# A change to a kernel

A Trainium2 kernel in Tile. Each change is traced through the code before it is run; then its result is given, and at the end why.

## The inputs

From the reference program:

~~~python
kernel_name = 'mk_gnn_ffn_d1_gnn_r8_9b7e7c'
~~~

The reference program's inputs, by name, type and shape:

~~~text
x: float32 [1250, 768]
src: int32 [21250]
dst: int32 [21250]
L0_gnn_W1: float32 [1024, 768]
L0_gnn_att_src1: float32 [8, 128]
L0_gnn_att_dst1: float32 [8, 128]
L0_gnn_b1: float32 [1024]
L0_gnn_W2: float32 [768, 1024]
L0_gnn_att_src2: float32 [1, 768]
L0_gnn_att_dst2: float32 [1, 768]
L0_gnn_b2: float32 [768]
L0_ffn_fc1_w: float32 [384, 768]
L0_ffn_fc1_b: float32 [384]
L0_ffn_fc2_w: float32 [768, 384]
L0_ffn_fc2_b: float32 [768]
L0_ffn_gate_pair: float32 [6, 2, 768]
L0_ffn_atom_in_w: float32 [5, 384, 768]
L0_ffn_atom_in_b: float32 [5, 384]
L0_ffn_atom_out_w: float32 [5, 768, 384]
L0_ffn_atom_out_b: float32 [5, 768]
L0_ffn_balance_bias: float32 [6, 2]
~~~

## The kernel

This version passes the check below. Parts that the changes do not touch are left out, as marked.

~~~python
from contextlib import ExitStack
import numpy as np
import concourse.bacc as bacc
import concourse.bass as bass
import concourse.tile as tile
from concourse import mybir
from concourse._compat import with_exitstack
from concourse.bass_utils import run_bass_kernel_spmd
from concourse.masks import make_identity
F32 = mybir.dt.float32
BF16 = mybir.dt.bfloat16
F16 = mybir.dt.float16
I32 = mybir.dt.int32
U16 = mybir.dt.uint16
AF = mybir.ActivationFunctionType
OP = mybir.AluOpType
AX = mybir.AxisListType
N = 1250
D = 768
E = 21250
H1, C1 = 8, 128
F1 = H1 * C1
HID = 384
NCLS = 6
NATOM = 5
B = 125
NB = N // B
EC = E // B
KD = D // 128
KH = HID // 128
LN_EPS = 1e-5
DEN_EPS = 1e-16
SLOPE = 0.2
CPB = EC // NB
MARGIN = 2
HALF = 64
WINDOWS = (
    (-MARGIN, -(-CPB * HALF // B) + MARGIN), (CPB * HALF // B - MARGIN, CPB + MARGIN)
)
NW = N + 128 - B + 1
ABSENT = 1e30
# ... lines 42 to 67 left out
):
    nc = tc.nc
    def pool(name, bufs=1, space=None, stack=ctx):
        if space is None:
            return stack.enter_context(tc.tile_pool(name=name, bufs=bufs, reuse_waits="tile"))
        return stack.enter_context(tc.tile_pool(name=name, bufs=bufs, space=space))
    const = pool("const")
    big = pool("big")
    dram = pool("dram", space=bass.MemoryType.DRAM)
    psum = pool("psum", space=bass.MemoryType.PSUM)
    mm_pool = [None]
    def ps_mm(name):
        return mm_pool[0].tile([128, 512], F32, tag="mm", name=name)
    def ps_tr(name):
        return psum.tile([128, 512], F32, tag="tr", bufs=2, name=name)
    def load_rows(t, a, eng=None):
        eng = eng or nc.sync
        eng.dma_start(t[:112], a[:112])
        eng.dma_start(t[112:B], a[112:B])
    def store_rows(a, t, eng=None):
        eng = eng or nc.sync
        eng.dma_start(a[:112], t[:112])
        eng.dma_start(a[112:B], t[112:B])
    graph = ExitStack()
    gpool = pool("graph", stack=graph)
    early = ExitStack()
    ep = pool("early", stack=early)
    psum_a = pool("psum_a", bufs=3, space=bass.MemoryType.PSUM, stack=early)
    mm_pool[0] = psum_a
    def ps_count(name):
        return psum_a.tile([128, 3 * 512], F32, tag="count", bufs=1, name=name)
    src_i = ep.tile([B, EC], I32, name="src_i")
    dst_i = ep.tile([B, EC], I32, name="dst_i")
    nc.sync.dma_start(dst_i, dst)
    nc.sync.dma_start(src_i, src)
    first_i = ep.tile([B, NB, CPB], I32, name="first_i")
    last_i = ep.tile([B, NB, CPB], I32, name="last_i")
    def halves_of(r):
        return [
            2 * o + j for o in (-1, 0, 1) for j in range(2)
            if WINDOWS[j][0] <= r - CPB * o < WINDOWS[j][1]
        ]
    def start_of(half):
        return half // 2 * B + half % 2 * HALF
    for t, bounds in (
        (first_i, [start_of(halves_of(r)[0]) for r in range(CPB)]),
# ... lines 114 to 123 left out
    node_i = ep.tile([B, NW], I32, tag="full", bufs=1, name="node_i")
    nc.gpsimd.iota(node_i, pattern=[[1, NW]], base=0, channel_multiplier=0)
    absent = gpool.tile([B, NB, N], BF16, name="absent")
    ct = gpool.tile([B, NB, N], U16, name="ct")
    ones = ep.tile([B, 1], F32, name="ones")
    nc.vector.memset(ones, 1.0)
    big_pos = ep.tile([B, 1], F32, name="big_pos")
    nc.vector.memset(big_pos, ABSENT)
    ident = const.tile([128, 128], F32, name="ident")
    make_identity(nc, ident)
    x_in = {}
    def load_x(b):
        x_in[b] = ep.tile([B, D], F32, tag="x", bufs=2, name=f"x{b}")
        load_rows(x_in[b], x[b * B : (b + 1) * B])
    b1c = const.tile([128, H1], F32, name="b1c")
    nc.sync.dma_start(b1c, b1)
    att = ep.tile([128, H1, 2 * H1], F32, name="att")
    nc.sync.dma_start(att, att1.rearrange("p h t g -> p h (t g)"))
    load_x(0)
    load_x(1)
    src_f = ep.tile([B, EC], F32, name="src_f")
    dst_f = ep.tile([B, EC], F32, name="dst_f")
    outside = ep.tile([B, EC], F32, name="outside")
    n_i = ep.tile([1, 1], I32, name="n_i")
    with tc.high_priority():
        nc.vector.tensor_copy(dst_f, dst_i)
        below = ep.tile([B, EC], F32, name="below")
        n_out = ep.tile([B, 1], F32, name="n_out")
        nc.vector.tensor_tensor(below, dst_f, first_i.rearrange("p b c -> p (b c)"), OP.is_lt)
        nc.vector.tensor_tensor(outside, dst_f, last_i.rearrange("p b c -> p (b c)"), OP.is_ge)
        nc.vector.scalar_tensor_tensor(
            outside, outside, 1.0, below, op0=OP.mult, op1=OP.add, accum_out=n_out
        )
        n_p = ps_tr("n_out_p")
        nc.tensor.matmul(n_p[:1, :1], n_out, ones, start=True, stop=True)
        nc.vector.tensor_copy(n_i, n_p[:1, :1])
        n_val = nc.values_load(n_i[:1, :1], min_val=0, max_val=E)
    nc.vector.tensor_copy(src_f, src_i)
    node = ep.tile([B, NW], F16, name="node")
    nc.vector.tensor_copy(node, node_i)
    def one_hot(name, col, nodes, tag, bufs):
        t = ep.tile([B, nodes.shape[-1]], BF16, tag=tag, bufs=bufs, name=name)
        nc.vector.tensor_scalar(t, nodes, col, None, op0=OP.is_equal)
        return t
    hot = {}
    def hot_chunk(c):
        halves = [h + c // CPB * 2 for h in halves_of(c % CPB)]
        halves = [h for h in halves if 0 <= h < 2 * NB]
        of = one_hot(f"of{c}", src_f[:, c : c + 1], node[:, :N], "of", 11)
        n0 = start_of(halves[0])
        w = start_of(halves[-1]) + HALF - n0
        to = ep.tile([B, 3 * HALF], BF16, tag="to", bufs=12, name=f"to{c}")
        nc.vector.tensor_scalar(
            to[:, :w], node[:, n0 : n0 + w], dst_f[:, c : c + 1], None, op0=OP.is_equal
        )
        return of, to, n0
    def count_block(b):
        p = ps_count(f"count{b}")
        spans = [(max(0, CPB * b + lo), min(EC, CPB * b + hi)) for lo, hi in WINDOWS]
        for i in range(max(hi - lo for lo, hi in WINDOWS)):
            now = [(j, CPB * b + WINDOWS[j][0] + i) for j in range(2)]
            now = [(j, c) for j, c in now if spans[j][0] <= c < spans[j][1]]
            for _, c in now:
                if c not in hot:
                    hot[c] = hot_chunk(c)
            for c0 in range(0, N, 512):
                c1 = min(N, c0 + 512)
                for j, c in now:
                    of, to, n0 = hot[c]
                    o = start_of(2 * b + j) - n0
                    nc.tensor.matmul(
                        p[HALF * j : HALF * (j + 1), c0:c1], to[:, o : o + HALF], of[:, c0:c1],
                        start=(c == spans[j][0]), stop=(c == spans[j][1] - 1),
                    )
        use_count(p[:B, :N], b, f"w{b}")
    def use_count(c, b, name):
        full = ep.tile([B, N], F32, tag="full", bufs=1, name=f"full_{name}")
        act_copy(full, c)
        nc.scalar.activation(absent[:, b], full, AF.Relu, bias=big_pos, scale=-ABSENT)
        transpose_blocks(
            lambda g, m: ct[:, g : g + m, b * B : (b + 1) * B],
            lambda i: full[:, i * B : (i + 1) * B],
            NB, B, B, 4, f"ctp_{name}", act_copy,
        )
    def count_all():
        count = absent.bitcast(U16)
        nc.vector.memset(count, 0)
        with tc.For_i(0, EC, 1) as c:
            cols = ep.tile([B, 2], F32, name="cols")
            for i, t in enumerate((src_f, dst_f)):
                nc.vector.tensor_copy(cols[:, i : i + 1], t[:, bass.ds(c, 1)])
            of = one_hot("g_src", cols[:, 0:1], node[:, :N], "of", 11)
            to = one_hot("g_dst", cols[:, 1:2], node[:, :N], "of", 11)
            for b in range(NB):
                p = ps_count(f"g_count{b}")
                for c0 in range(0, N, 512):
                    c1 = min(N, c0 + 512)
                    nc.tensor.matmul(
                        p[:B, c0:c1], to[:, b * B : (b + 1) * B], of[:, c0:c1], start=True, stop=True
                    )
                nc.vector.tensor_tensor(count[:, b], p[:B, :N], count[:, b], OP.add)
        for b in range(NB):
            use_count(count[:, b], b, f"g{b}")
    def layernorm_stats(mv, t, sp, name):
        st = sp.tile([B, 2, 6], F32, tag="st", bufs=2, name=name)
        for i in range(2):
            nc.vector.bn_stats(st[:, i], t[:, i * 384 : (i + 1) * 384])
        nc.vector.bn_aggr(mv, st)
    def transpose_blocks(dst_of, src_of, n, rows, cols, per, name, evac):
        for g in range(0, n, per):
            m = min(per, n - g)
            p = ps_tr(f"{name}_{g}")
            pv = p[:cols, : m * rows].rearrange("p (c j) -> p c j", c=m)
            for i in range(m):
                nc.tensor.transpose(pv[:, i, :], src_of(g + i), ident[:rows, :rows])
            evac(dst_of(g, m), pv)
    def act_copy(o, i):
        nc.scalar.activation(o, i, AF.Copy)
    vt = [ps_mm(f"vt{g}") for g in range(2)]
    for h in range(H1):
        w1h = ep.tile([128, D], F32, tag="w1h", bufs=2, name=f"w1h{h}")
        nc.sync.dma_start(w1h, w1[h * C1 : (h + 1) * C1])
        for g in range(2):
            nc.tensor.matmul(
                vt[g][: 2 * H1, :384], att[:, h], w1h[:, g * 384 : (g + 1) * 384],
                start=(h == 0), stop=(h == H1 - 1),
            )
    vt_s = ep.tile([2 * H1, D], F32, tag="w1h", bufs=2, name="vt_s")
    for g in range(2):
        act_copy(vt_s[:, g * 384 : (g + 1) * 384], vt[g][: 2 * H1, :384])
    v = ep.tile([128, KD, 2 * H1], F32, name="v")
    transpose_blocks(
        lambda g, m: v[:, g : g + m, :], lambda i: vt_s[:, i * 128 : (i + 1) * 128],
        KD, 2 * H1, 128, KD, "vp", act_copy,
    )
    w1s = big.tile([128, KD, F1], F32, tag="w", name="w1s")
    for g in range(2):
        nc.sync.dma_start(
            w1s[:, :, g * 512 : (g + 1) * 512],
            w1t[:, g * 512 : (g + 1) * 512].rearrange("(k p) f -> p k f", p=128),
        )
    HW = NB * (C1 + 1)
    groups, h1v = [], []
    def new_group():
        t = big.tile([128, 4, HW], F32, tag="g", bufs=2, name=f"g{len(groups)}")
        groups.append(t)
        h1v.append(t[:B].rearrange("p h (b c) -> p h b c", c=C1 + 1))
        nc.gpsimd.memset(h1v[-1][:, :, :, C1 : C1 + 1], 1.0)
    rows4 = big.tile([128, 4, HW], F32, tag="g", bufs=2, name="rows4")
    new_group()
    a1 = const.tile([B, 2, H1, NB], F32, name="a1")
    xt = big.tile([128, KD, N], F32, tag="t", name="xt")
    def norm_block1(b):
        if b + 2 < NB:
            load_x(b + 2)
        xb = x_in.pop(b)
        mv = ep.tile([B, 2], F32, tag="mv", bufs=2, name=f"mv{b}")
        layernorm_stats(mv, xb, ep, f"st{b}")
        rstd = ep.tile([B, 1], F32, tag="rstd", bufs=2, name=f"rstd{b}")
        nc.vector.tensor_scalar(rstd, mv[:, 1:2], LN_EPS, None, op0=OP.add)
        nc.scalar.activation(rstd, rstd, AF.Sqrt)
        nc.vector.reciprocal(rstd, rstd)
        shift = ep.tile([B, 1], F32, tag="shift", bufs=2, name=f"shift{b}")
        nc.vector.scalar_tensor_tensor(shift, mv[:, 0:1], -1.0, rstd, op0=OP.mult, op1=OP.mult)
        nc.scalar.activation(xb, xb, AF.Identity, bias=shift, scale=rstd)
        c = slice(b * B, (b + 1) * B)
        transpose_blocks(
            lambda g, m: xt[:, g : g + m, c], lambda i: xb[:, i * 128 : (i + 1) * 128],
            KD, B, 128, 3, f"xtp{b}", act_copy,
        )
        p = ps_mm(f"a1p{b}")
        for k in range(KD):
            nc.tensor.matmul(
                p[:B, : 2 * H1], xt[:, k, c], v[:, k, :], start=(k == 0), stop=(k == KD - 1)
            )
        act_copy(a1[:, :, :, b], p[:B, : 2 * H1].rearrange("p (t h) -> p t h", t=2))
    def h1_block(g, b):
        p = ps_mm(f"h1p{b}_{g}")
        for k in range(KD):
            nc.tensor.matmul(
                p[:B], xt[:, k, b * B : (b + 1) * B], w1s[:, k, g * 512 : (g + 1) * 512],
                start=(k == 0), stop=(k == KD - 1),
            )
        act_copy(h1v[g][:, :, b, :C1], p[:B].rearrange("p (h c) -> p h c", h=4))
    for b in range(NB):
        norm_block1(b)
    def rows_to_dram(cols, n, name, sp):
        p = ps_tr(f"{name}_p")
        nc.tensor.transpose(p[:n, :B], cols, ident[:B, :B])
        s = sp.tile([80, B], F32, tag="rowst", bufs=2, name=f"{name}_s")
        nc.vector.tensor_copy(s[:n], p[:n, :B])
        d = dram.tile([n, B], F32, name=f"{name}_d")
        nc.sync.dma_start(d, s[:n])
        return d
    def low_high(a_s, shape, name):
        lo = const.tile(shape, F32, name=f"{name}_lo")
        nc.vector.tensor_scalar(lo, a_s, SLOPE, None, op0=OP.mult)
        hi = const.tile(shape, F32, name=f"{name}_hi")
        nc.vector.tensor_scalar(hi, a_s, 1.0 - SLOPE, None, op0=OP.mult)
        return lo, hi
    as1_d = rows_to_dram(a1[:, 0].rearrange("p h b -> p (h b)"), H1 * NB, "as1", ep)
    as1_lo, as1_hi = low_high(a1[:, 0], [B, H1, NB], "as1")
    class Head:
        pass
    def load_source_row(hd, sp, as_d, r0, name, row=None, bufs=2):
        hd.src_row = row
        if row is None:
            hd.src_row = sp.tile([B, N], F32, tag="src_row", bufs=bufs, name=f"srow_{name}")
        nc.sync.dma_start(
            hd.src_row, as_d[r0 : r0 + NB].rearrange("b p -> (b p)").partition_broadcast(B)
        )
        hd.top = sp.tile([B, NB], F32, tag=f"top_{name}", name=f"top_{name}")
    unused = gpool.tile([B, N], BF16, name="unused")
    def top_of_block(hd, b):
        nc.vector.tensor_tensor_reduce(
            out=unused, in0=hd.src_row, in1=absent[:, b], scale=1.0, scalar=-ABSENT,
            op0=OP.subtract, op1=OP.max, accum_out=hd.top[:, b : b + 1],
        )
    def load_destination_rows(hd, sp, a_dst, name, bufs):
        u = sp.tile([B, NB], F32, tag="u", bufs=2, name=f"u_{name}")
        nc.vector.tensor_add(u, hd.top, a_dst)
        nc.vector.scalar_tensor_tensor(u, u, SLOPE, u, op0=OP.mult, op1=OP.max)
        r = sp.tile([B, 2, NB], F32, tag="r", bufs=2, name=f"r_{name}")
        nc.vector.tensor_sub(r[:, 0], a_dst, u)
        nc.vector.scalar_tensor_tensor(r[:, 1], a_dst, SLOPE, u, op0=OP.mult, op1=OP.subtract)
        d = rows_to_dram(r.rearrange("p t b -> p (t b)"), 2 * NB, f"r_{name}", sp)
        hd.rows = sp.tile([B, 2, N], F32, tag="rows", bufs=bufs, name=f"rows_{name}")
        nc.sync.dma_start(
            hd.rows.rearrange("p t n -> p (t n)"), d.rearrange("b p -> (b p)").partition_broadcast(B)
        )
    def weights(o, hd, lo, hi, s, c0, c1):
        nc.vector.scalar_tensor_tensor(
            o, hd.rows[:, 0, c0:c1], hi, hd.rows[:, 1, c0:c1], op0=OP.add, op1=OP.max
        )
        nc.scalar.activation(o, o, AF.Exp, bias=lo, scale=1.0)
        nc.vector.scalar_tensor_tensor(o, o, 1.0, ct[:, s, c0:c1], op0=OP.min, op1=OP.mult)
    heads = [Head() for _ in range(H1)]
    for h in range(4):
        load_source_row(heads[h], gpool, as1_d, h * NB, f"h{h}", rows4[:B, h, :N])
    def first_tops(blocks, hs=range(4)):
        for b in blocks:
            for h in hs:
                top_of_block(heads[h], b)
    for b in range(NB):
        count_block(b)
        h1_block(0, b)
        if b < NB - 1:
            first_tops([b])
    with tc.If(n_val > 0):
        count_all()
        first_tops(range(NB - 1))
    early.close()
    mm_pool[0] = pool("psum_b", bufs=6, space=bass.MemoryType.PSUM)
    attn = ExitStack()
    ap = pool("attn", stack=attn)
    for h in range(2):
        first_tops([NB - 1], [h])
        load_destination_rows(heads[h], ap, a1[:, 1, h], f"h{h}", 2)
    first_tops([NB - 1], [2, 3])
    new_group()
    fill = [lambda b=b: h1_block(1, b) for b in range(NB)]
    for h in (4, 5):
        load_source_row(heads[h], ap, as1_d, h * NB, f"h{h}")
        for b in range(NB):
            top_of_block(heads[h], b)
    for _ in range(5):
        fill.pop(0)()
    tops = []
    for h in (6, 7):
        tops.append(lambda h=h: load_source_row(heads[h], ap, as1_d, h * NB, f"h{h}"))
        tops += [lambda h=h, b=b: top_of_block(heads[h], b) for b in range(NB)]
    PER = 3
    NG = -(-NB // PER)
    def finish_head(h, acc):
        rec = ap.tile([B, NB], F32, tag="rec", bufs=2, name=f"rec{h}")
        avs = []
        for g in range(NG):
            n = min(PER, NB - g * PER)
            avs.append(acc[g][:B, : n * (C1 + 1)].rearrange("p (j c) -> p j c", j=n))
            nc.vector.tensor_scalar(
                rec[:, g * PER : g * PER + n], avs[g][:, :, C1], DEN_EPS, None, op0=OP.add
            )
        nc.vector.reciprocal(rec, rec)
        for g in range(NG):
            n = min(PER, NB - g * PER)
            av = avs[g]
            on = ap.tile([B, PER, C1], F32, tag="on", bufs=3, name=f"on{h}_{g}")
            for j in range(n):
                d = g * PER + j
                nc.scalar.activation(on[:, j], av[:, j, :C1], AF.Copy, scale=rec[:, d : d + 1])
            p = ps_tr(f"h1tp{h}_{g}")
            for j in range(n):
# ... lines 416 to 420 left out
    att2c = const.tile([128, KD, 2], F32, name="att2c")
    nc.sync.dma_start(att2c, att2)
    v2 = const.tile([128, H1, 2], F32, name="v2")
    def fold_att2():
        w2n = big.tile([128, KD, F1], F32, tag="w", name="w2n")
# ... lines 426 to 436 left out
        v2_row = ap.tile([2, F1], F32, name="v2_row")
# ... lines 438 to 446 left out
    for h in range(H1):
        hd = heads[h]
        acc = [ps_mm(f"acc{h}_{g}") for g in range(NG)]
        for s in range(NB):
            pt = ap.tile([B, N], F32, tag="pt", bufs=3, name=f"pt{h}_{s}")
# ... lines 452 to 454 left out
            for d in range(NB):
                g, j = divmod(d, PER)
                nc.tensor.matmul(
                    acc[g][:B, j * (C1 + 1) : (j + 1) * (C1 + 1)],
                    pt[:, d * B : (d + 1) * B], h1v[h // 4][:, h % 4, s, :],
                    start=(s == 0 and j == 0), stop=(s == NB - 1), skip_group_check=True,
                )
            if s == 0 and todo is not None:
                finish_head(*todo)
            if fill and s == 4:
                fill.pop(0)()
                if len(fill) > 3 - h:
                    fill.pop(0)()
        if h + 2 < H1:
            load_destination_rows(heads[h + 2], ap, a1[:, 1, h + 2], f"h{h + 2}", 2)
        if h == 4:
            fold_att2()
        todo = h, acc
    finish_head(*todo)
    attn.close()
    second = ExitStack()
    sp = pool("second", stack=second)
    a2_row = sp.tile([2, N], F32, name="a2_row")
    spans = [(0, 3), (3, 6), (6, 8), (8, 10)]
    p = ps_mm("a2p")
    for h in range(H1):
        for j, (b0, b1) in enumerate(spans):
            nc.tensor.matmul(
                p[32 * j : 32 * j + 2, : (b1 - b0) * B], v2[:, h],
                groups[h // 4][:, h % 4, b0 * B : b1 * B], start=(h == 0), stop=(h == H1 - 1),
            )
    for j, (b0, b1) in enumerate(spans):
        nc.vector.tensor_copy(
            a2_row[:, b0 * B : b1 * B], p[32 * j : 32 * j + 2, : (b1 - b0) * B]
        )
    as2_d = dram.tile([NB, B], F32, name="as2_d")
    nc.sync.dma_start(as2_d.rearrange("b p -> (b p)"), a2_row[0:1].rearrange("o n -> (o n)"))
    a2 = const.tile([B, NB, 2], F32, name="a2")
    p = ps_tr("a2tp")
    for b in range(NB):
        nc.tensor.transpose(
            p[:B, 2 * b : 2 * b + 2], a2_row[:, b * B : (b + 1) * B], ident[:2, :2]
        )
    nc.vector.tensor_copy(a2, p[:B, : 2 * NB].rearrange("p (b t) -> p b t", t=2))
    as2_lo, as2_hi = low_high(a2[:, :, 0], [B, NB], "as2")
    hd = Head()
    load_source_row(hd, sp, as2_d, 0, "l2", bufs=1)
    for b in range(NB):
        top_of_block(hd, b)
    load_destination_rows(hd, sp, a2[:, :, 1], "l2", 1)
    b2r = sp.tile([B, D], F32, name="b2r")
    nc.sync.dma_start(b2r, b2.partition_broadcast(B))
    w2s = big.tile([128, H1, D], F32, tag="w", name="w2s")
    for g in range(2):
        nc.sync.dma_start(
            w2s[:, 4 * g : 4 * g + 4],
            w2t[g * 512 : (g + 1) * 512].rearrange("(k p) f -> p k f", p=128),
        )
    h2 = big.tile([B, NB, D + 1], F32, tag="t", name="h2")
    nc.gpsimd.memset(h2[:, :, D : D + 1], 1.0)
    pt2 = []
    def weights2(q):
        pt2.append(sp.tile([B, NB, 2 * B], F32, tag="pt2", bufs=3, name=f"pt2_{q}"))
        for s in range(NB):
            weights(
                pt2[q][:, s], hd, as2_lo[:, s : s + 1], as2_hi[:, s : s + 1], s,
                2 * q * B, 2 * (q + 1) * B,
            )
    for q in range(3):
        weights2(q)
    for b in range(NB):
        for g in range(2):
            p = ps_mm(f"h2p{b}_{g}")
            for h in range(H1):
                nc.tensor.matmul(
                    p[:B, :384], groups[h // 4][:, h % 4, b * B : (b + 1) * B],
                    w2s[:, h, g * 384 : (g + 1) * 384], start=(h == 0), stop=(h == H1 - 1),
                )
            act_copy(h2[:, b, g * 384 : (g + 1) * 384], p[:B, :384])
    wf = big.tile([128, KD * HID + KH * D], F32, tag="w", name="wf")
    wf1 = wf[:, : KD * HID].rearrange("p (k f) -> p k f", k=KD)
    wf2 = wf[:, KD * HID :].rearrange("p (k f) -> p k f", k=KH)
    nc.sync.dma_start(wf1, fc1t.rearrange("(k p) f -> p k f", p=128))
    nc.sync.dma_start(wf2, fc2t.rearrange("(k p) f -> p k f", p=128))
    x2h = [big.tile([B, NB // 2, D], F32, tag="g", bufs=2, name=f"x2_{i}") for i in range(2)]
    x2 = [x2h[d // (NB // 2)][:, d % (NB // 2)] for d in range(NB)]
    mv2 = const.tile([B, NB, 2], F32, name="mv2")
    rstd2 = const.tile([B, NB], F32, name="rstd2")
    for q in range(NB // 2):
        pt = pt2[q]
        for i in range(2):
            d = 2 * q + i
            xb = sp.tile([B, D], F32, tag="xb", bufs=2, name=f"xb{d}")
            load_rows(xb, x[d * B : (d + 1) * B])
            nc.gpsimd.tensor_add(xb, xb, b2r)
            acc = [ps_mm(f"acc2_{d}_{g}") for g in range(2)]
            for g, (c0, c1) in ((1, (384, D + 1)), (0, (0, 384))):
                for s in range(NB):
                    nc.tensor.matmul(
                        acc[g][:B, : c1 - c0], pt[:, s, i * B : (i + 1) * B], h2[:, s, c0:c1],
                        start=(s == 0), stop=(s == NB - 1),
                    )
            rec = sp.tile([B, 1], F32, tag="rec2", bufs=2, name=f"rec2_{d}")
            nc.vector.tensor_scalar(rec, acc[1][:B, 384:385], DEN_EPS, None, op0=OP.add)
            nc.vector.reciprocal(rec, rec)
            for g in (1, 0):
# ... lines 561 to 574 left out
    fc1c = fp.tile([128, KH], F32, name="fc1c")
    nc.sync.dma_start(fc1c, fc1b)
    fc2br = fp.tile([B, D], F32, name="fc2br")
    nc.sync.dma_start(fc2br, fc2b.partition_broadcast(B))
    gp = fp.tile([NCLS, 2, D], F32, name="gp")
    nc.sync.dma_start(gp, gate_pair)
    cb = fp.tile([NCLS, 2, D], F32, name="cb")
    nc.sync.dma_start(cb, cand_b)
    bal = fp.tile([NCLS, 2], F32, name="bal")
    nc.sync.dma_start(bal, balance)
    cls = fp.tile([NCLS, D], F32, name="cls")
    xt2 = [fp.tile([128, KD, 2, B], F32, tag="xt2", bufs=2, name=f"xt2_{q}") for q in range(NB // 2)]
    def norm_block(d):
        xn = fp.tile([B, D], F32, tag="xn", bufs=2, name=f"xn{d}")
        nc.vector.tensor_scalar(
            xn, x2[d], mv2[:, d, 0:1], rstd2[:, d : d + 1], op0=OP.subtract, op1=OP.mult
        )
        if d == 0:
            nc.vector.tensor_copy(cls, xn[:NCLS])
        transpose_blocks(
            lambda g, m: xt2[d // 2][:, g : g + m, d % 2, :], lambda i: xn[:, i * 128 : (i + 1) * 128],
            KD, B, 128, 3, f"xt2p{d}", lambda o, i: nc.vector.tensor_copy(o, i),
        )
    def ffn_block(q):
        gt = fp.tile([128, KH, 2, B], F32, tag="gt", bufs=2, name=f"gt{q}")
# ... lines 600 to 610 left out
        for i in range(2):
            d = 2 * q + i
            o = fp.tile([B, D], F32, tag="o", bufs=3, name=f"o{d}")
# ... lines 614 to 629 left out
    w_more = big.tile([128, 3, KD * HID], F32, tag="t", name="w_more")
    def load_atom(key, src_t, k):
        i = len(w_slots)
        if 4 <= i < 7:
            t = w_more[:, i - 4]
        else:
            t = fp.tile([128, KD * HID], F32, tag="w_atom", bufs=4, name=f"w_{key[0]}{key[1]}")
        v = t.rearrange("p (k f) -> p k f", k=k)
        nc.sync.dma_start(v, src_t.rearrange("(k p) f -> p k f", p=128))
        w_slots[key] = v
# ... lines 640 to 643 left out
    b_in = fp.tile([128, HID], F32, name="b_in")
    for a in range(4):
        nc.sync.dma_start(b_in[32 * a : 32 * a + 32], atom_in_b[a].partition_broadcast(32))
    b_in4 = fp.tile([32, HID], F32, name="b_in4")
# ... lines 648 to 650 left out
    cls_t = fp.tile([128, KD, 32], F32, name="cls_t")
# ... lines 652 to 656 left out
    sq = fp.tile([NCLS, 3], F32, name="sq")
    cls_out = fp.tile([NCLS, D], F32, name="cls_out")
# ... lines 659 to 666 left out
    gin = fp.tile([NCLS, D], F32, name="gin")
    nc.vector.tensor_scalar(gin, cls, sq[:, 2:3], None, op0=OP.mult)
    logit = fp.tile([NCLS, 2], F32, name="logit")
# ... lines 670 to 675 left out
    lmax = fp.tile([NCLS, 1], F32, name="lmax")
    nc.vector.tensor_reduce(lmax, logit, AX.X, OP.max)
    prob = fp.tile([NCLS, 2], F32, name="prob")
    nc.vector.tensor_scalar(prob, logit, lmax, None, op0=OP.subtract)
    nc.scalar.activation(prob, prob, AF.Exp)
    psm = fp.tile([NCLS, 1], F32, name="psm")
# ... lines 682 to 684 left out
    pick = fp.tile([NCLS, 2], F32, name="pick")
# ... lines 686 to 688 left out
    hid = fp.tile([128, KH, NATOM, 32], F32, name="hid")
    hid_r = fp.tile([128, HID], F32, name="hid_r")
    hid_r4 = fp.tile([32, HID], F32, name="hid_r4")
# ... lines 692 to 704 left out
    for t, p, bias, n, a0 in ((hid_r, hp, b_in, 128, 0), (hid_r4, hp4, b_in4, 32, 4)):
# ... lines 706 to 708 left out
        pv = pt[:, : KH * n].rearrange("p (m j) -> p m j", m=KH)
# ... lines 710 to 714 left out
    routed = fp.tile([128, NATOM, KH, 32], F32, name="routed")
# ... lines 716 to 721 left out
    for r1, r0 in ((0, 3), (1, 4), (2, None)):
# ... lines 723 to 732 left out
    cand = fp.tile([NCLS, 2, D], F32, name="cand")
# ... lines 734 to 741 left out
    nc.vector.scalar_tensor_tensor(
        cls_out, cand[:, 1], pick[:, 1:2], cls_out, op0=OP.mult, op1=OP.add
    )
    nc.sync.dma_start(out[:NCLS], cls_out)
    for q in range(3, NB // 2):
        if q + 1 < NB // 2:
# ... lines 748 to 750 left out
def kernel(x, src, dst, L0_gnn_W1, L0_gnn_att_src1, L0_gnn_att_dst1, L0_gnn_b1, L0_gnn_W2,
           L0_gnn_att_src2, L0_gnn_att_dst2, L0_gnn_b2, L0_ffn_fc1_w, L0_ffn_fc1_b, L0_ffn_fc2_w,
           L0_ffn_fc2_b, L0_ffn_gate_pair, L0_ffn_atom_in_w, L0_ffn_atom_in_b, L0_ffn_atom_out_w,
           L0_ffn_atom_out_b, L0_ffn_balance_bias):
    a = np.asarray
    def chunks(v):
        v = a(v)
        v = v.reshape(*v.shape[:-1], -1, 128)
        return np.moveaxis(v, -1, 0)
    out_b = a(L0_ffn_atom_out_b)
    att1 = np.zeros((C1, H1, 2, H1), np.float32)
    for h in range(H1):
        att1[:, h, 0, h] = a(L0_gnn_att_src1)[h]
        att1[:, h, 1, h] = a(L0_gnn_att_dst1)[h]
    ins = {
        "x": a(x),
        "src": a(src).reshape(EC, B).T,
        "dst": a(dst).reshape(EC, B).T,
        "w1": a(L0_gnn_W1),
        "w1t": a(L0_gnn_W1).T,
        "att1": att1,
        "b1": chunks(L0_gnn_b1),
        "w2t": a(L0_gnn_W2).T,
        "w2": a(L0_gnn_W2),
        "att2": np.stack(
            [chunks(a(L0_gnn_att_src2).reshape(-1)), chunks(a(L0_gnn_att_dst2).reshape(-1))], axis=2
        ),
# ... lines 778 to 791 left out
    for name, v in ins.items():
        v = np.ascontiguousarray(v)
        arrays[f"in_{name}"] = v
        args.append(
            nc.dram_tensor(f"in_{name}", v.shape, mybir.dt.from_np(v.dtype), kind="ExternalInput").ap()
        )
    args.append(nc.dram_tensor("out_0", (N, D), F32, kind="ExternalOutput").ap())
# ... lines 799 to 803 left out
~~~

## The check

Each version is built for the chip and then run in the instruction-level simulator with its race detector on. The run must end, and the outputs must be finite and agree with the reference within bounds. A version can fail by a data race, a semaphore race, a deadlock, NaN or inf, wrong values, a read of memory that it has not written, or a refusal by the build. The simulator fills memory that was never written with NaN and refuses most reads of bytes that still belong to an earlier tile. Tile gives a tile its slot at its first write; tiles of one tag take their slots in the order in which the code first writes them, while other ready work may be reordered; a deadlock over slots is found when the kernel is built. The race detector takes semaphore waits and drains, with what follows from them, as order. Queue order serves between TensorE's matmuls and transposes, except in the row-tile case below; on another engine it does not order a compute instruction's write after an earlier compute instruction's read, whatever the distance. It also counts as data races, when nothing orders them, two engines on one PSUM bank and 32-partition quadrant, reads included; two matmuls from different row tiles of one tiling mode into one bank and quadrant; and two Pool instructions in which different Q7 cores both read or both write the same 16 partitions, the cores being counted from each operand's start partition. A wait on an engine's compute instruction covers its earlier compute instructions. Most reads of SBUF or PSUM bytes last written under another tensor's name are refused, padding included.

## Change 1, to the kernel above

~~~diff
--- before.py
+++ after.py
@@ -100,6 +100,25 @@
     dst_i = ep.tile([B, EC], I32, name="dst_i")
     nc.sync.dma_start(dst_i, dst)
     nc.sync.dma_start(src_i, src)
+    HW = NB * (C1 + 1)
+    x6 = big.tile([128, 4 * HW], F32, tag="gb", name="x6")
+    x_in = [x6[:B, b * D : (b + 1) * D] for b in range(6)]
+    x_in += [None] * 4
+    def load_x(b):
+        if b >= 6:
+            x_in[b] = ep.tile([128, N], F32, tag="xs", bufs=2, name=f"x{b}")[:B, :D]
+        load_rows(x_in[b], x[b * B : (b + 1) * B])
+    for b in range(4):
+        load_x(b)
+    att = ep.tile([128, H1, 32], F32, name="att")
+    nc.sync.dma_start(att, att1)
+    w1n = big.tile([128, H1, D], F32, tag="w", name="w1n")
+    for i in range(2):
+        nc.sync.dma_start(
+            w1n[:, 4 * i : 4 * i + 4], w1[i * 512 : (i + 1) * 512].rearrange("(h p) d -> p h d", p=128)
+        )
+    for b in range(4, 8):
+        load_x(b)
     first_i = ep.tile([B, NB, CPB], I32, name="first_i")
     last_i = ep.tile([B, NB, CPB], I32, name="last_i")
     def halves_of(r):
@@ -131,23 +150,15 @@
     nc.vector.memset(big_pos, ABSENT)
     ident = const.tile([128, 128], F32, name="ident")
     make_identity(nc, ident)
-    x_in = {}
-    def load_x(b):
-        x_in[b] = ep.tile([B, D], F32, tag="x", bufs=2, name=f"x{b}")
-        load_rows(x_in[b], x[b * B : (b + 1) * B])
     b1c = const.tile([128, H1], F32, name="b1c")
     nc.sync.dma_start(b1c, b1)
-    att = ep.tile([128, H1, 2 * H1], F32, name="att")
-    nc.sync.dma_start(att, att1.rearrange("p h t g -> p h (t g)"))
-    load_x(0)
-    load_x(1)
     src_f = ep.tile([B, EC], F32, name="src_f")
     dst_f = ep.tile([B, EC], F32, name="dst_f")
     outside = ep.tile([B, EC], F32, name="outside")
     n_i = ep.tile([1, 1], I32, name="n_i")
     with tc.high_priority():
         nc.vector.tensor_copy(dst_f, dst_i)
-        below = ep.tile([B, EC], F32, name="below")
+        below = ep.tile([B, EC], F32, tag="edge", name="below")
         n_out = ep.tile([B, 1], F32, name="n_out")
         nc.vector.tensor_tensor(below, dst_f, first_i.rearrange("p b c -> p (b c)"), OP.is_lt)
         nc.vector.tensor_tensor(outside, dst_f, last_i.rearrange("p b c -> p (b c)"), OP.is_ge)
@@ -161,6 +172,8 @@
     nc.vector.tensor_copy(src_f, src_i)
     node = ep.tile([B, NW], F16, name="node")
     nc.vector.tensor_copy(node, node_i)
+    minus_dst = ep.tile([B, EC], F32, tag="edge", name="minus_dst")
+    nc.vector.tensor_scalar(minus_dst, dst_f, -1.0, None, op0=OP.mult)
     def one_hot(name, col, nodes, tag, bufs):
         t = ep.tile([B, nodes.shape[-1]], BF16, tag=tag, bufs=bufs, name=name)
         nc.vector.tensor_scalar(t, nodes, col, None, op0=OP.is_equal)
@@ -169,13 +182,15 @@
     def hot_chunk(c):
         halves = [h + c // CPB * 2 for h in halves_of(c % CPB)]
         halves = [h for h in halves if 0 <= h < 2 * NB]
-        of = one_hot(f"of{c}", src_f[:, c : c + 1], node[:, :N], "of", 11)
+        of = one_hot(f"of{c}", src_f[:, c : c + 1], node[:, :N], "of", 10)
         n0 = start_of(halves[0])
         w = start_of(halves[-1]) + HALF - n0
-        to = ep.tile([B, 3 * HALF], BF16, tag="to", bufs=12, name=f"to{c}")
-        nc.vector.tensor_scalar(
-            to[:, :w], node[:, n0 : n0 + w], dst_f[:, c : c + 1], None, op0=OP.is_equal
-        )
+        to = ep.tile([B, 3 * HALF], BF16, tag="to", bufs=11, name=f"to{c}")
+        away = ep.tile([B, 3 * HALF], F16, tag="away", bufs=2, name=f"away{c}")
+        nc.scalar.activation(
+            away[:, :w], node[:, n0 : n0 + w], AF.Abs, bias=minus_dst[:, c : c + 1], scale=1.0
+        )
+        nc.scalar.activation(to[:, :w], away[:, :w], AF.Relu, bias=ones, scale=-1.0)
         return of, to, n0
     def count_block(b):
         p = ps_count(f"count{b}")
@@ -212,8 +227,8 @@
             cols = ep.tile([B, 2], F32, name="cols")
             for i, t in enumerate((src_f, dst_f)):
                 nc.vector.tensor_copy(cols[:, i : i + 1], t[:, bass.ds(c, 1)])
-            of = one_hot("g_src", cols[:, 0:1], node[:, :N], "of", 11)
-            to = one_hot("g_dst", cols[:, 1:2], node[:, :N], "of", 11)
+            of = one_hot("g_src", cols[:, 0:1], node[:, :N], "of", 10)
+            to = one_hot("g_dst", cols[:, 1:2], node[:, :N], "of", 10)
             for b in range(NB):
                 p = ps_count(f"g_count{b}")
                 for c0 in range(0, N, 512):
@@ -239,64 +254,68 @@
             evac(dst_of(g, m), pv)
     def act_copy(o, i):
         nc.scalar.activation(o, i, AF.Copy)
+    xt = big.tile([128, KD, N], F32, tag="t", name="xt")
+    def norm_blocks(blocks):
+        n = len(blocks)
+        mv = ep.tile([B, n, 2], F32, tag="mv", bufs=2, name=f"mv{blocks[0]}")
+        for i, b in enumerate(blocks):
+            layernorm_stats(mv[:, i], x_in[b], ep, f"st{b}")
+        rstd = ep.tile([B, n], F32, tag="rstd", bufs=2, name=f"rstd{blocks[0]}")
+        nc.vector.tensor_scalar(rstd, mv[:, :, 1], LN_EPS, None, op0=OP.add)
+        nc.scalar.activation(rstd, rstd, AF.Sqrt)
+        nc.vector.reciprocal(rstd, rstd)
+        shift = ep.tile([B, n], F32, tag="shift", bufs=2, name=f"shift{blocks[0]}")
+        nc.vector.scalar_tensor_tensor(shift, mv[:, :, 0], -1.0, rstd, op0=OP.mult, op1=OP.mult)
+        for i, b in enumerate(blocks):
+            xb = x_in[b]
+            nc.scalar.activation(
+                xb, xb, AF.Identity, bias=shift[:, i : i + 1], scale=rstd[:, i : i + 1]
+            )
+            transpose_blocks(
+                lambda g, m: xt[:, g : g + m, b * B : (b + 1) * B],
+                lambda i: xb[:, i * 128 : (i + 1) * 128],
+                KD, B, 128, 3, f"xtp{b}", act_copy,
+            )
+    count_block(0)
+    norm_blocks(range(4))
+    for b in range(8, NB):
+        load_x(b)
     vt = [ps_mm(f"vt{g}") for g in range(2)]
-    for h in range(H1):
-        w1h = ep.tile([128, D], F32, tag="w1h", bufs=2, name=f"w1h{h}")
-        nc.sync.dma_start(w1h, w1[h * C1 : (h + 1) * C1])
-        for g in range(2):
+    for g in range(2):
+        for h in range(H1):
+            j = h % 4
             nc.tensor.matmul(
-                vt[g][: 2 * H1, :384], att[:, h], w1h[:, g * 384 : (g + 1) * 384],
-                start=(h == 0), stop=(h == H1 - 1),
-            )
-    vt_s = ep.tile([2 * H1, D], F32, tag="w1h", bufs=2, name="vt_s")
+                vt[g][32 * j : 32 * j + 32, :384], att[:, h], w1n[:, h, g * 384 : (g + 1) * 384],
+                start=(h < 4), stop=(h >= 4),
+            )
+    vt_s = ep.tile([128, D], F32, name="vt_s")
     for g in range(2):
-        act_copy(vt_s[:, g * 384 : (g + 1) * 384], vt[g][: 2 * H1, :384])
-    v = ep.tile([128, KD, 2 * H1], F32, name="v")
-    transpose_blocks(
-        lambda g, m: v[:, g : g + m, :], lambda i: vt_s[:, i * 128 : (i + 1) * 128],
-        KD, 2 * H1, 128, KD, "vp", act_copy,
-    )
+        act_copy(vt_s[:, g * 384 : (g + 1) * 384], vt[g][:, :384])
+    pick_head = ep.tile([128, 32], F32, name="pick_head")
+    nc.vector.tensor_add(pick_head, ident[:, 0:32], ident[:, 32:64])
+    for j in (2, 3):
+        nc.vector.tensor_add(pick_head, pick_head, ident[:, 32 * j : 32 * j + 32])
+    v = ep.tile([128, KD, 32], F32, name="v")
+    p = ps_tr("vp")
+    for k in range(KD):
+        nc.tensor.matmul(
+            p[:, 32 * k : 32 * k + 32], vt_s[:, k * 128 : (k + 1) * 128], pick_head,
+            start=True, stop=True,
+        )
+    act_copy(v, p[:, : 32 * KD].rearrange("p (k j) -> p k j", k=KD))
     w1s = big.tile([128, KD, F1], F32, tag="w", name="w1s")
     for g in range(2):
         nc.sync.dma_start(
             w1s[:, :, g * 512 : (g + 1) * 512],
             w1t[:, g * 512 : (g + 1) * 512].rearrange("(k p) f -> p k f", p=128),
         )
-    HW = NB * (C1 + 1)
     groups, h1v = [], []
     def new_group():
-        t = big.tile([128, 4, HW], F32, tag="g", bufs=2, name=f"g{len(groups)}")
+        t = big.tile([128, 4, HW], F32, tag="ga" if not groups else "gb", name=f"g{len(groups)}")
         groups.append(t)
         h1v.append(t[:B].rearrange("p h (b c) -> p h b c", c=C1 + 1))
         nc.gpsimd.memset(h1v[-1][:, :, :, C1 : C1 + 1], 1.0)
-    rows4 = big.tile([128, 4, HW], F32, tag="g", bufs=2, name="rows4")
     new_group()
-    a1 = const.tile([B, 2, H1, NB], F32, name="a1")
-    xt = big.tile([128, KD, N], F32, tag="t", name="xt")
-    def norm_block1(b):
-        if b + 2 < NB:
-            load_x(b + 2)
-        xb = x_in.pop(b)
-        mv = ep.tile([B, 2], F32, tag="mv", bufs=2, name=f"mv{b}")
-        layernorm_stats(mv, xb, ep, f"st{b}")
-        rstd = ep.tile([B, 1], F32, tag="rstd", bufs=2, name=f"rstd{b}")
-        nc.vector.tensor_scalar(rstd, mv[:, 1:2], LN_EPS, None, op0=OP.add)
-        nc.scalar.activation(rstd, rstd, AF.Sqrt)
-        nc.vector.reciprocal(rstd, rstd)
-        shift = ep.tile([B, 1], F32, tag="shift", bufs=2, name=f"shift{b}")
-        nc.vector.scalar_tensor_tensor(shift, mv[:, 0:1], -1.0, rstd, op0=OP.mult, op1=OP.mult)
-        nc.scalar.activation(xb, xb, AF.Identity, bias=shift, scale=rstd)
-        c = slice(b * B, (b + 1) * B)
-        transpose_blocks(
-            lambda g, m: xt[:, g : g + m, c], lambda i: xb[:, i * 128 : (i + 1) * 128],
-            KD, B, 128, 3, f"xtp{b}", act_copy,
-        )
-        p = ps_mm(f"a1p{b}")
-        for k in range(KD):
-            nc.tensor.matmul(
-                p[:B, : 2 * H1], xt[:, k, c], v[:, k, :], start=(k == 0), stop=(k == KD - 1)
-            )
-        act_copy(a1[:, :, :, b], p[:B, : 2 * H1].rearrange("p (t h) -> p t h", t=2))
     def h1_block(g, b):
         p = ps_mm(f"h1p{b}_{g}")
         for k in range(KD):
@@ -305,12 +324,43 @@
                 start=(k == 0), stop=(k == KD - 1),
             )
         act_copy(h1v[g][:, :, b, :C1], p[:B].rearrange("p (h c) -> p h c", h=4))
-    for b in range(NB):
-        norm_block1(b)
+    count_block(1)
+    norm_blocks(range(4, 8))
+    norm_blocks(range(8, NB))
+    spans = [(0, 3), (3, 6), (6, 8), (8, 10)]
+    p = ps_mm("a1p")
+    for k in range(KD):
+        for j, (b0, b1) in enumerate(spans):
+            nc.tensor.matmul(
+                p[32 * j : 32 * j + 32, : (b1 - b0) * B], v[:, k], xt[:, k, b0 * B : b1 * B],
+                start=(k == 0), stop=(k == KD - 1),
+            )
+    a1_row = ep.tile([128, 3 * B], F32, name="a1_row")
+    act_copy(a1_row[:64], p[:64, : 3 * B])
+    act_copy(a1_row[64:, : 2 * B], p[64:, : 2 * B])
+    as1_d = dram.tile([H1, N], F32, name="as1_d")
+    for j, (b0, b1) in enumerate(spans):
+        nc.sync.dma_start(
+            as1_d[:, b0 * B : b1 * B], a1_row[32 * j : 32 * j + H1, : (b1 - b0) * B]
+        )
+    p = ps_tr("a1tp")
+    for j, (b0, b1) in enumerate(spans):
+        q = slice(32 * j, 32 * j + 32)
+        for b in range(b0, b1):
+            nc.tensor.transpose(
+                p[:B, 32 * b : 32 * b + 32], a1_row[q, (b - b0) * B : (b - b0 + 1) * B], ident[q, q]
+            )
+    a1 = const.tile([B, 2, H1, NB], F32, name="a1")
+    nc.vector.tensor_copy(
+        a1,
+        p[:B, : 32 * NB].rearrange("p (b j) -> p b j", b=NB)[:, :, : 2 * H1].rearrange(
+            "p b (t h) -> p t h b", t=2
+        ),
+    )
     def rows_to_dram(cols, n, name, sp):
         p = ps_tr(f"{name}_p")
         nc.tensor.transpose(p[:n, :B], cols, ident[:B, :B])
-        s = sp.tile([80, B], F32, tag="rowst", bufs=2, name=f"{name}_s")
+        s = sp.tile([2 * NB, B], F32, tag="rowst", bufs=2, name=f"{name}_s")
         nc.vector.tensor_copy(s[:n], p[:n, :B])
         d = dram.tile([n, B], F32, name=f"{name}_d")
         nc.sync.dma_start(d, s[:n])
@@ -321,18 +371,18 @@
         hi = const.tile(shape, F32, name=f"{name}_hi")
         nc.vector.tensor_scalar(hi, a_s, 1.0 - SLOPE, None, op0=OP.mult)
         return lo, hi
-    as1_d = rows_to_dram(a1[:, 0].rearrange("p h b -> p (h b)"), H1 * NB, "as1", ep)
     as1_lo, as1_hi = low_high(a1[:, 0], [B, H1, NB], "as1")
     class Head:
         pass
-    def load_source_row(hd, sp, as_d, r0, name, row=None, bufs=2):
-        hd.src_row = row
-        if row is None:
-            hd.src_row = sp.tile([B, N], F32, tag="src_row", bufs=bufs, name=f"srow_{name}")
-        nc.sync.dma_start(
-            hd.src_row, as_d[r0 : r0 + NB].rearrange("b p -> (b p)").partition_broadcast(B)
-        )
-        hd.top = sp.tile([B, NB], F32, tag=f"top_{name}", name=f"top_{name}")
+    tops_of = []
+    def load_source_row(hd, sp, row, name, to=None, tag="src_row", bufs=2):
+        if to is None:
+            to = sp.tile([128, N], F32, tag=tag, bufs=bufs, name=f"srow_{name}")
+        nc.sync.dma_start(to, row.partition_broadcast(128))
+        hd.src_row = to[:B]
+    for h in range(H1 + 1):
+        top_tile = const.tile([B, NB], F32, name=f"top{h}")
+        tops_of.append(top_tile)
     unused = gpool.tile([B, N], BF16, name="unused")
     def top_of_block(hd, b):
         nc.vector.tensor_tensor_reduce(
@@ -347,10 +397,11 @@
         nc.vector.tensor_sub(r[:, 0], a_dst, u)
         nc.vector.scalar_tensor_tensor(r[:, 1], a_dst, SLOPE, u, op0=OP.mult, op1=OP.subtract)
         d = rows_to_dram(r.rearrange("p t b -> p (t b)"), 2 * NB, f"r_{name}", sp)
-        hd.rows = sp.tile([B, 2, N], F32, tag="rows", bufs=bufs, name=f"rows_{name}")
+        t = sp.tile([128, 2, N], F32, tag="rows", bufs=bufs, name=f"rows_{name}")
         nc.sync.dma_start(
-            hd.rows.rearrange("p t n -> p (t n)"), d.rearrange("b p -> (b p)").partition_broadcast(B)
-        )
+            t.rearrange("p t n -> p (t n)"), d.rearrange("b p -> (b p)").partition_broadcast(128)
+        )
+        hd.rows = t[:B]
     def weights(o, hd, lo, hi, s, c0, c1):
         nc.vector.scalar_tensor_tensor(
             o, hd.rows[:, 0, c0:c1], hi, hd.rows[:, 1, c0:c1], op0=OP.add, op1=OP.max
@@ -358,39 +409,48 @@
         nc.scalar.activation(o, o, AF.Exp, bias=lo, scale=1.0)
         nc.vector.scalar_tensor_tensor(o, o, 1.0, ct[:, s, c0:c1], op0=OP.min, op1=OP.mult)
     heads = [Head() for _ in range(H1)]
-    for h in range(4):
-        load_source_row(heads[h], gpool, as1_d, h * NB, f"h{h}", rows4[:B, h, :N])
-    def first_tops(blocks, hs=range(4)):
+    for h in range(H1):
+        heads[h].top = tops_of[h]
+    rows4 = big.tile([128, 4, HW], F32, tag="gb", name="rows4")
+    EARLY = 5
+    for h in range(EARLY):
+        load_source_row(
+            heads[h], ep, as1_d[h], f"h{h}", rows4[:, h, :N] if h < 4 else None, tag="xs"
+        )
+    def first_tops(blocks, hs=range(EARLY)):
         for b in blocks:
             for h in hs:
                 top_of_block(heads[h], b)
-    for b in range(NB):
+    behind = {4: (0, 1), 5: (2, 3), 6: (4,), 7: (5,), 8: (6,), 9: (7, 8)}
+    for b in range(2, NB):
         count_block(b)
+        if b == 2:
+            h1_block(0, 0)
+            h1_block(0, 1)
         h1_block(0, b)
-        if b < NB - 1:
-            first_tops([b])
+        first_tops(behind.get(b, ()))
     with tc.If(n_val > 0):
         count_all()
         first_tops(range(NB - 1))
+    for h in range(EARLY):
+        first_tops([NB - 1], [h])
     early.close()
     mm_pool[0] = pool("psum_b", bufs=6, space=bass.MemoryType.PSUM)
     attn = ExitStack()
     ap = pool("attn", stack=attn)
     for h in range(2):
-        first_tops([NB - 1], [h])
         load_destination_rows(heads[h], ap, a1[:, 1, h], f"h{h}", 2)
-    first_tops([NB - 1], [2, 3])
     new_group()
     fill = [lambda b=b: h1_block(1, b) for b in range(NB)]
-    for h in (4, 5):
-        load_source_row(heads[h], ap, as1_d, h * NB, f"h{h}")
+    for h in range(EARLY, EARLY + 1):
+        load_source_row(heads[h], ap, as1_d[h], f"h{h}")
         for b in range(NB):
             top_of_block(heads[h], b)
     for _ in range(5):
         fill.pop(0)()
     tops = []
-    for h in (6, 7):
-        tops.append(lambda h=h: load_source_row(heads[h], ap, as1_d, h * NB, f"h{h}"))
+    for h in range(EARLY + 1, H1):
+        tops.append(lambda h=h: load_source_row(heads[h], ap, as1_d[h], f"h{h}"))
         tops += [lambda h=h, b=b: top_of_block(heads[h], b) for b in range(NB)]
     PER = 3
     NG = -(-NB // PER)
@@ -474,8 +534,7 @@
     attn.close()
     second = ExitStack()
     sp = pool("second", stack=second)
-    a2_row = sp.tile([2, N], F32, name="a2_row")
-    spans = [(0, 3), (3, 6), (6, 8), (8, 10)]
+    a2_row = sp.tile([2, N], F32, tag="src_row", bufs=1, name="a2_row")
     p = ps_mm("a2p")
     for h in range(H1):
         for j, (b0, b1) in enumerate(spans):
@@ -487,8 +546,8 @@
         nc.vector.tensor_copy(
             a2_row[:, b0 * B : b1 * B], p[32 * j : 32 * j + 2, : (b1 - b0) * B]
         )
-    as2_d = dram.tile([NB, B], F32, name="as2_d")
-    nc.sync.dma_start(as2_d.rearrange("b p -> (b p)"), a2_row[0:1].rearrange("o n -> (o n)"))
+    as2_d = dram.tile([1, N], F32, name="as2_d")
+    nc.sync.dma_start(as2_d, a2_row[0:1])
     a2 = const.tile([B, NB, 2], F32, name="a2")
     p = ps_tr("a2tp")
     for b in range(NB):
@@ -498,7 +557,8 @@
     nc.vector.tensor_copy(a2, p[:B, : 2 * NB].rearrange("p (b t) -> p b t", t=2))
     as2_lo, as2_hi = low_high(a2[:, :, 0], [B, NB], "as2")
     hd = Head()
-    load_source_row(hd, sp, as2_d, 0, "l2", bufs=1)
+    hd.top = tops_of[H1]
+    load_source_row(hd, sp, as2_d[0], "l2", bufs=1)
     for b in range(NB):
         top_of_block(hd, b)
     load_destination_rows(hd, sp, a2[:, :, 1], "l2", 1)
@@ -536,7 +596,7 @@
     wf2 = wf[:, KD * HID :].rearrange("p (k f) -> p k f", k=KH)
     nc.sync.dma_start(wf1, fc1t.rearrange("(k p) f -> p k f", p=128))
     nc.sync.dma_start(wf2, fc2t.rearrange("(k p) f -> p k f", p=128))
-    x2h = [big.tile([B, NB // 2, D], F32, tag="g", bufs=2, name=f"x2_{i}") for i in range(2)]
+    x2h = [big.tile([B, NB // 2, D], F32, tag=t, name=f"x2_{t}") for t in ("ga", "gb")]
     x2 = [x2h[d // (NB // 2)][:, d % (NB // 2)] for d in range(NB)]
     mv2 = const.tile([B, NB, 2], F32, name="mv2")
     rstd2 = const.tile([B, NB], F32, name="rstd2")
@@ -758,10 +818,10 @@
         v = v.reshape(*v.shape[:-1], -1, 128)
         return np.moveaxis(v, -1, 0)
     out_b = a(L0_ffn_atom_out_b)
-    att1 = np.zeros((C1, H1, 2, H1), np.float32)
+    att1 = np.zeros((C1, H1, 32), np.float32)
     for h in range(H1):
-        att1[:, h, 0, h] = a(L0_gnn_att_src1)[h]
-        att1[:, h, 1, h] = a(L0_gnn_att_dst1)[h]
+        att1[:, h, h] = a(L0_gnn_att_src1)[h]
+        att1[:, h, H1 + h] = a(L0_gnn_att_dst1)[h]
     ins = {
         "x": a(x),
         "src": a(src).reshape(EC, B).T,
~~~

### Trace

1. Hunks in order.
- Loads: new `x6` (tag "gb", 5160 fp32 wide), `x_in[6..9]` in tag "xs" (bufs 2), `att` 32 columns wide, `w1n` in tag "w".
- Old `load_x` and `att` removed; `below` and `minus_dst` share tag "edge" (1 slot).
- `hot_chunk`, `count_all`: "of" 11→10, "to" 12→11; `to` built on ScalarE through `away`.
- `norm_blocks`; `count_block(0)` hoisted; `vt` in four quadrants; `v` by matmul with `pick_head`; tags "ga"/"gb".
- `a1p` column-tiled; `a1_row`; `as1_d` [8, N]; `a1tp` transposes from partitions 0/32/64/96.
- `rowst` resized; source and destination rows on 128 partitions; tops in `const`; EARLY = 5; `behind` schedule.
- `a2_row` shares "src_row"; `as2_d` [1, N]; `x2h` tags; host `att1` layout.

2. "xs" slots. x6 and x7 take both slots. `load_x(8)` and `load_x(9)` need them released, which happens after the transposes in `norm_blocks(range(4, 8))`. The DMAs of `w1s` follow x8 and x9 in the code. Is there a cycle? `norm_blocks(4..7)` needs x4..x7, the "mv", "rstd", "shift" and "st" slots and `ps_tr`. None depends on x8 or `w1s`. `w1s` waits for `w1n`, released by the `vt` matmuls, which need only `att` and `w1n`. `srow_h4` takes x8's slot after `norm_blocks(8, 9)`. No cycle forms.

3. "of" and "to" slots. EC = 170, CPB = 17. WINDOWS = ((-2, 9+2), (8-2, 19)) = ((-2, 11), (6, 19)), 13 trips each. For block b, trip i uses chunks 17b-2+i (j=0) and 17b+6+i (j=1).
- Chunks +6..+10 are made for j=1 at i=0..4 and reread by j=0 at i=8..12.
- Chunks +15..+18 are made at i=9..12 and reread in block b+1 at i=0..3.
- Peak: at i=12 the live chunks are +10 and +15..+18, five. At i=7 they are +6..+10, +5 and +13, seven. At i=3 they are +1, +6..+9, with the carried +2 already gone, about six.
- Slots come from a free pool, so 10 and 11 exceed the peak of seven or eight.

4. ScalarE one-hot. `away = |node - dst|`. `node` is F16 with values below 1254, all exact below 2048. `Relu(1 - away)` is 1 at equality and 0 for any integer distance of at least 1. `minus_dst` takes the "edge" slot after `below`'s only reader, the `scalar_tensor_tensor`. `to[:, o : o + HALF]` stays inside `[:w]` as before. The values match `is_equal`.

5. `vt` groups. Output partitions 32j..32j+31, with h = j starting and h = j+4 stopping. For g=0: h=0..3 start quadrants 0..3, then h=4..7 accumulate. The Trainium skill, PSUM — Partial Sum Buffer, states that a starting matmul clears bits only on the quadrants it writes, so the four groups are independent. The operands start at partition 0 with K=128, so these are column tiles, not row tiles. All 128 partitions × 384 columns are written before `act_copy`.

6. `v`. `pick_head[p, c]` is 1 where p mod 32 = c, so the matmul sums the four quadrants, giving the sum over all eight heads. Columns 16..31 are zero. Six matmuls of 32 columns use 192 ≤ 512 columns, each with start and stop and no accumulation; earlier data stays readable. All `tensor_add` inputs start at partition 0. This closes.

7. `a1p` and `a1_row`. Quadrants 0 and 1 get 375 columns, quadrants 2 and 3 get 250. The copies cover `[:64, :375]` and `[64:, :250]`. The DMAs read rows 32j..32j+7 at (b1-b0)·125 columns, all written. Rows 0..7 are the source logits, which matches `att1[:, h, h]`.

8. `a1tp` transposes. `p = ps_tr("a1tp")` is one tile of [128, 512] fp32, one 2 KiB bank. The loop by hand:
- b=0,1,2: input `a1_row[0:32, ...]`, identity `ident[0:32, 0:32]`, output `p[:125, 0:96]`.
- b=3,4,5: input partitions 32..63, identity `ident[32:64, 32:64]`, output columns 96..191.
- b=6,7: partitions 64..95, columns 192..255.
- b=8,9: partitions 96..127, columns 256..319.

The Trainium skill, TensorE: Matmul & The Clock Gate, says a transpose is a matmul and that the row tile follows the operands' SBUF start partition, at 0/32/64/96. Both operands start at 32j, so the position is legal. With K=32 these are row tiles 0, 1, 2 and 3 of one tiling mode.

9. Do they meet in one bank and quadrant? Every output spans partitions 0..124, so all four quadrants of the same bank. Columns are disjoint, but a collision goes by bank and quadrant, not by address. The Trainium skill, PSUM — Partial Sum Buffer, warns that different row tiles may not access one bank at once and that software has to synchronise them.

10. Does anything order b=2 against b=3? Both run on TensorE, and Tile gives two TensorE instructions queue order only, which the check rejects across row tiles.
- b=0 waits for ScalarE's `act_copy(a1_row[:64], ...)`, which also covers b=3's input. So b=3 needs no new wait.
- b=6 waits for the second `act_copy`. That copy depends on the `a1p` matmuls, which precede b=0, so it implies nothing about b=0..5 completing.
- b=8 reads the same copy as b=6 and gains no wait.
- The only reader of `p` is the `tensor_copy` into `a1`, after b=9.

No semaphore on an earlier transpose lies between the row tiles. The boundaries 2→3, 5→6 and 7→8 are unordered writes into one bank and quadrant, and this holds on every schedule. The older `a2tp` loop does not compare: all its operands start at partition 0.

11. Tops. `behind` covers blocks 0..8, each after its `count_block`; block 9 follows the `If`. All ten columns of `tops_of[0..4]` are written before `load_destination_rows`. Head 4's last read of `srow_h4` comes before `early.close()`. Head 5 is filled directly; heads 6 and 7 go through `tops`, consumed in lines left out.

12. "gb" order: `x6`, `rows4`, g1, `x2_gb`. `rows4` is written after `as1_d`, which follows every read of `x6`. g1's memset follows the last tops. `x2_ga` and `x2_gb` follow the `h2p` matmuls that read both groups. `rows4[:, h, :N]` is read only where the DMA wrote.

13. `a2_row` and `srow_l2` share one slot. `a2_row`'s readers are the `as2_d` DMA and the `a2tp` transposes, and neither needs `srow_l2`. `rowst` is now used only with n = 20. `spans` is defined earlier and `count_block`'s own `spans` is local.

14. Space. `big` is unchanged: "ga" + "gb" equal the old 2 × 20640 bytes, and `w1n` is 24576 bytes like `w1s`. In `early`, the bytes added are xs 10000, vt_s 3072, a1_row 1500, away 768, att 512, v 384 and pick_head 128, totalling 16364. Removed are x 6144, w1h 6144, of 2500, to 384 and rowst 1000, totalling 16172. The net growth is about 200 bytes, plus roughly 360 in `const`. The full total cannot be formed. The deciding lines of ffn_block, finish_head, fold_att2 and kernel are partly left out.

15. Weighing. Slots, values and initialisation close in steps 2–7 and 11–13. A refusal for space is possible but growth is small. The certain fault is in steps 8–10: the `a1tp` transposes from four row tiles write one PSUM bank with queue order alone. The forecast is a data race reported at the first row-tile change in `a1tp`.

Verdict before the run: it fails with a data race (chance of passing: 8 in 100).

### Result

The version failed with a data race.

~~~text
PsumBankConflict: PSUM bank conflict (core 0): PE WRITE(a1tp_814) and the earlier PE WRITE(a1tp_814) both use PSUM bank 0, partitions 0-31, and nothing orders them: the earlier instruction is PE instruction #601 and engine PE is only synchronized with PE instructions through #597. PSUM collision: two Tensor Engine matmuls from different row tiles (stationary operands at SBUF partitions 0 and 32, tiling mode 32x128) write the same PSUM bank quadrant (partitions 0-124 and 0-124) without ordering. The PE array runs different row tiles of one tiling mode concurrently; on trn2 this is NRT error 1004 (PSUM_COLLISION) at 4 or more fp32 columns per matmul and silently wrong sums at 1-2 columns.
Prior Instruction I-817 :  PE Matmult out=[dt.float32@a1tp_814_set+64:[[512, 125], [1, 32]]] in=[dt.float32@ident_119_set:[[128, 32], [1, 32]], dt.float32@a1_row_806_set+250:[[375, 32], [1, 125]]] start_tensor_calc=True stop_tensor_calc=True is_transpose=True tile_size=(32, 128) tile_position=(0, 0) 
Current Instruction I-818 :  PE Matmult out=[dt.float32@a1tp_814_set+96:[[512, 125], [1, 32]]] in=[dt.float32@ident_119_set+4128:[[128, 32], [1, 32]], dt.float32@a1_row_806_set+12000:[[375, 32], [1, 125]]] start_tensor_calc=True stop_tensor_calc=True is_transpose=True tile_size=(32, 128) tile_position=(32, 0) 
~~~

## Trying a fix

Steps 8 to 10 found it: I-817 is b=2 (offset 64, row tile 0), I-818 is b=3 (offset 96, row tile 32), both in bank 0 of `a1tp`. PE's synchronisation reaches #597, short of #601. Each row tile needs its own PSUM tile.

~~~diff
--- before.py
+++ after.py
@@ -344,18 +344,19 @@
             as1_d[:, b0 * B : b1 * B], a1_row[32 * j : 32 * j + H1, : (b1 - b0) * B]
         )
-    p = ps_tr("a1tp")
+    a1 = const.tile([B, 2, H1, NB], F32, name="a1")
     for j, (b0, b1) in enumerate(spans):
+        p = ps_tr(f"a1tp{j}")
         q = slice(32 * j, 32 * j + 32)
-        for b in range(b0, b1):
+        n = b1 - b0
+        for i in range(n):
             nc.tensor.transpose(
-                p[:B, 32 * b : 32 * b + 32], a1_row[q, (b - b0) * B : (b - b0 + 1) * B], ident[q, q]
-            )
-    a1 = const.tile([B, 2, H1, NB], F32, name="a1")
-    nc.vector.tensor_copy(
-        a1,
-        p[:B, : 32 * NB].rearrange("p (b j) -> p b j", b=NB)[:, :, : 2 * H1].rearrange(
-            "p b (t h) -> p t h b", t=2
-        ),
-    )
+                p[:B, 32 * i : 32 * i + 32], a1_row[q, i * B : (i + 1) * B], ident[q, q]
+            )
+        nc.vector.tensor_copy(
+            a1[:, :, :, b0:b1],
+            p[:B, : 32 * n].rearrange("p (b j) -> p b j", b=n)[:, :, : 2 * H1].rearrange(
+                "p b (t h) -> p t h b", t=2
+            ),
+        )
     def rows_to_dram(cols, n, name, sp):
         p = ps_tr(f"{name}_p")
~~~

Each `a1tp` tile now holds one row tile. Two live tiles have separate banks, and a reused slot of "tr" waits for the VectorE copy that read it, so no two row tiles meet unordered. PSUM keeps its 2 + 3 + 3 banks, and the copies cover blocks 0..9 once. The sliced four-dimensional output is a small risk. A later fault, hidden until now or resting on left-out lines, is the larger one. Chance of passing: 80 in 100.

The patched version passed the check.

The run confirms that with one row tile to a PSUM tile the check reports no race and the outputs agree with the reference; the patched version was not run on a chip. This cures the fault. It gives up the single `tensor_copy` for four, and the j=2 and j=3 transposes must each wait for a freed "tr" slot. "Each row tile needs its own PSUM tile" is too strong: a semaphore wait between row tiles would also serve.

## Why change 1 failed

The deciding rule is in the message and in the Trainium skill, PSUM — Partial Sum Buffer, which agree: different row tiles of one tiling mode must not write one bank and quadrant without synchronisation, even at disjoint columns. Before the change no such pair arose here: `a1` was filled from `a1p` matmuls, and the `as1` transpose was a single one whose operands start at partition 0.

A chip would be harmed: by the same two sources, such a collision at 4 or more fp32 columns raises error 1004, and these writes have 32 (not run on a chip).

The trace in hindsight. Steps 8–10 decided it. The boundaries 5→6 and 7→8 were not reported on their own; the patched version removes them too.

Step 3 miscounts at i=3: "+1, +6..+9, with the carried +2 already gone, about six". With `CPB * b + WINDOWS[j][0] + i`, j=0 reads +1 at i=3 (carried chunks are -2..+1) and makes +2 only at i=4. Live chunks are +1 and +6..+9, five. The peak of seven holds.

Step 11 rested on left-out lines for heads 6 and 7; step 14 could not form the total. The failing version reached the simulator, so space and slot order passed the build; the patched version keeps those lines and agrees with the reference in simulation.

To carry over. When a change slices a matmul's or transpose's SBUF operands at different start partitions (0/32/64/96), list the PSUM bank and quadrants of each output. Different row tiles of one tiling mode in one bank and quadrant need a wait or an explicit drain between them, or separate PSUM tiles; disjoint columns and TensorE queue order do not protect them.
